# A change to a kernel

A Trainium2 kernel in raw Bass. Each change is traced through the code before it is run; then its result is given, and at the end why.

## The inputs

From the reference program:

~~~python
kernel_name = 'mk_seq_preln_d1_jaxref_r8_92c32f'
~~~

The reference program's inputs, by name, type and shape:

~~~text
L0_attn_x: float32 [16, 256, 128]
L0_attn_norm_w: float32 [128]
L0_attn_op_w: float32 [128, 128]
L0_attn_op_b: float32 [128]
L0_attn_f_in_w: float32 [514, 64]
L0_attn_f_conv_w: float32 [384, 4]
L0_attn_f_conv_b: float32 [384]
L0_attn_f_dt_bias: float32 [2]
L0_attn_f_A_log: float32 [2]
L0_attn_f_D: float32 [2]
L0_attn_f_gnorm_w: float32 [128]
L0_attn_f_outp_w: float32 [64, 128]
L0_attn_b_in_w: float32 [514, 64]
L0_attn_b_conv_w: float32 [384, 4]
L0_attn_b_conv_b: float32 [384]
L0_attn_b_dt_bias: float32 [2]
L0_attn_b_A_log: float32 [2]
L0_attn_b_D: float32 [2]
L0_attn_b_gnorm_w: float32 [128]
L0_attn_b_outp_w: float32 [64, 128]
L0_ffn_gate_w: float32 [64, 128]
L0_ffn_gate_bias: float32 [64]
L0_ffn_Wg: float32 [64, 88, 128]
L0_ffn_Wu: float32 [64, 88, 128]
L0_ffn_Wd: float32 [64, 128, 88]
L0_ffn_Sg: float32 [176, 128]
L0_ffn_Su: float32 [176, 128]
L0_ffn_Sd: float32 [128, 176]
~~~

## The kernel

This version passes the check below. Parts that the changes do not touch are left out, as marked.

~~~python
from contextlib import ExitStack
import concourse.bass as bass
from concourse import mybir
F32 = mybir.dt.float32
F32R = mybir.dt.float32r
ALU = mybir.AluOpType
ACT = mybir.ActivationFunctionType
X = mybir.AxisListType.X
P = 128
B, L, C = 16, 256, 128
T = B * L
HALF = C // 2
JT = L // P
NT = T // P
NHD = 2
HD = 64
LB = L + P
KCONV = 4
E, I, TOPK, NG, TOPG, SCALE = 64, 88, 8, 8, 4, 2.5
# ... lines 20 to 24 left out
TB = 512
NB = T // TB
BT = TB // P
# ... lines 28 to 39 left out
GN = (35, 36)
# ... lines 41 to 43 left out
def bidirectional_mamba_moe(nc, x_d, cols_d, rows_d, inw_d, mo_d, gwt_d, wall_d, const_d, out_d):
    decay_d = nc.dram_tensor("decay_scratch", (2 * NHD, T), F32, kind="Internal").ap()
    x2_d = nc.dram_tensor("x2_scratch", (T, C), F32, kind="Internal").ap()
    with ExitStack() as ctx:
# ... lines 48 to 54 left out
        x3_hi = [sb(f"x3_hi{i}", [P, TB], F32R) for i in range(2)]
        x3_lo = [sb(f"x3_lo{i}", [P, TB], F32R) for i in range(2)]
        h_hi = [sb(f"h_hi{i}", [P, TB], F32R) for i in range(2)]
        h_lo = [sb(f"h_lo{i}", [P, TB], F32R) for i in range(2)]
        gw_hi = sb("gw_hi", [P, E], F32R)
        gw_lo = sb("gw_lo", [P, E], F32R)
        scan_eye = sb("scan_eye", [P, LB])
        ident = scan_eye[:, 0:P]
        tri = sb("tri", [P, NG * NG])
        rows = sb("rows", [P, NROW])
        half_neg = sb("half_neg", [P, NT])
        eps_t = sb("eps_t", [P, BT])
# ... lines 67 to 69 left out
        used = [0]
        def cut(*shape):
            n = 1
            for s in shape:
                n *= s
            at = used[0]
            used[0] += n
            assert used[0] <= ARENA, used[0]
            v = arena[:, at:at + n]
            if len(shape) == 2:
                return v.rearrange("p (a b) -> p a b", a=shape[0])
            if len(shape) == 3:
                return v.rearrange("p (a b c) -> p a b c", a=shape[0], b=shape[1])
            return v
        cols = cut(NCOL)
        wproj = cut(2, 7, P)
        mo_w = cut(2, P)
        dt_all = cut(NT, 2 * NHD)
# ... lines 88 to 109 stand in the diff
        inw = cut(2, 4, HALF)
        xT_pro = cut(2, TB)
        stats = cut(NT, 6)
        mv = cut(NT, 2)
        variance, root, newton, factor = (cut(2, NT) for _ in range(4))
        mo_sb = cut(4, P)
        gwt = cut(E)
        wdt = cut(2 * NHD)
        ea = cut(2 * NHD)
        sp_arg, sp_abs, sp_e, sp_s, sp_s2, sp_p = (wnat[:, 0, i, :] for i in range(6))
        decT = sp_s
        def x_block(n):
            if n in (4, 5):
# ... lines 123 to 154 stand in the diff
        params_in = sem("params_in")
        x_all_in = [sem(f"x_all_in{i}") for i in range(NB)]
        init_done = sem("init_done")
        stats_ready = sem("stats_ready")
# ... lines 159 to 182 left out
        gw_ready = sem("gw_ready")
# ... lines 184 to 187 left out
        t_ready = sem("t_ready")
        stack_ready = sem("stack_ready")
        proj_ready = sem("proj_ready")
        silu_ready = sem("silu_ready")
# ... lines 192 to 202 left out
        msq_ready = sem("msq_ready")
# ... lines 204 to 207 left out
        x2_ready = sem("x2_ready")
        x2_out = [sem(f"x2_out{i}") for i in range(2)]
# ... lines 210 to 212 left out
        mamba_over = sem("mamba_over")
        x2_in = sem("x2_in")
        stat2_ready = sem("stat2_ready")
        mv2_ready = sem("mv2_ready")
        rs2_half = sem("rs2_half")
        rs2_ready = sem("rs2_ready")
        x3_ready = sem("x3_ready")
        x3T_ready = sem("x3T_ready")
        x2T_ready = sem("x2T_ready")
        x3hi_ready = sem("x3hi_ready")
        x2T_copied = sem("x2T_copied")
        x3lo_ready = sem("x3lo_ready")
        logits_ready = sem("logits_ready")
        nexp_ready = sem("nexp_ready")
# ... lines 227 to 229 left out
        rwb_ready = sem("rwb_ready")
# ... lines 231 to 238 left out
        lov_ready = sem("lov_ready")
        down_done = sem("down_done")
        ob_ready = sem("ob_ready")
        out_sent = sem("out_sent")
        block = ctx.enter_context(nc.Block())
        def sequences(eng, body):
            body(0, 0, 0)
            body(1, 0, 1)
            with eng.Fori(0, B // 2 - 2) as k:
                body(k * 2 + 2, k + 1, 0)
                body(k * 2 + 3, k + 1, 1)
            body(14, 7, 0)
            body(15, 7, 1)
        def blocks(eng, body):
            with eng.Fori(0, NB // 2 - 1) as k:
                body(k * 2, 0, True)
# ... lines 255 to 260 stand in the diff
            eng.sem_inc(s, 1)
            eng.wait_ge(s, 5)
        def bc(ap, axis, n):
            v = ap.unsqueeze(axis)
# ... lines 265 to 268 left out
        def _(sp):
            sp.dma_start(cols, cols_d).then_inc(inw_in, 16)
            sp.dma_start(inw, inw_d).then_inc(inw_in, 16)
            x_v = x_d.rearrange("(n p) c -> p n c", p=P)
            for n in range(NB):
                if n >= 6:
                    sp.wait_ge(xproT_ready, n - 5)
                sp.dma_start(x_block(n), x_v[:, BT * n:BT * n + BT, :]).then_inc(x_all_in[n], 16)
                if n == 0:
                    sp.dma_start(scan_eye[:, :], const_d[:, K_SCAN:K_SCAN + LB]).then_inc(eye_in, 16)
                if n == 5:
                    sp.dma_start(rows[:, :], rows_d.partition_broadcast(P).rearrange("p a c -> p (a c)")).then_inc(params_in, 16)
                    sp.dma_start(mo_sb[0:HALF, :, :], mo_d).then_inc(params_in, 16)
                    sp.dma_start(gwt, gwt_d).then_inc(params_in, 16)
                    sp.dma_start(tri[:, :], const_d[:, K_TRI:NK]).then_inc(params_in, 16)
            x_seq = x_d.rearrange("(b j p) c -> p b j c", p=P, j=JT)
            x2_seq = x2_d.rearrange("(b j p) c -> p b j c", p=P, j=JT)
            def load_x(b, par):
                sp.dma_start(xt[par], x_seq[:, bass.ds(b, 1), :, :].rearrange("p o j c -> p (o j) c")).then_inc(x_in[par], 16)
            def load_decay(b, d):
                spans = (((1, 1, L - 1), (L + 1, P + 1, P - 1)), ((0, 0, P - 1), (P, 0, L - 1)))[d]
# ... lines 290 to 295 stand in the diff
            load_x(1, 1)
            sp.wait_ge(decT_copied, 1)
            for r in range(2 * NHD):
                sp.dma_start(decay_d[r, :].rearrange("(n t) -> n t", t=P),
                             decT[r:P - (2 * NHD - 1) + r:2 * NHD, :]).then_inc(dec_out, 16)
            load_w(0, 0)
            load_w(0, 1)
            sp.wait_ge(dec_out, 16 * 2 * NHD)
            sp.wait_ge(pads_ready, 8)
# ... lines 305 to 310 stand in the diff
                        load_w(b, j)
                if not last(b, 2):
                    sp.wait_ge(base_half, b * 2 + 2)
                    sp.wait_ge(u_ready, b * 2 + 2)
                    load_x(b + 2, par)
                if not last(b, 1):
                    for d in range(2):
                        sp.wait_ge(l_ready, b * 2 + d + 1)
                        load_decay(b + 1, d)
                if not (isinstance(b, int) and b == 0):
                    store_x2(b - 1, 1 - par)
            def store_x2(b, par):
                sp.wait_ge(x2_ready, b * 2 + 2)
                sp.dma_start(x2_seq[:, bass.ds(b, 1), :, :].rearrange("p o j c -> p (o j) c"), base[par]).then_inc(x2_out[par], 16)
            sequences(sp, body)
            store_x2(15, 1)
            sp.wait_ge(x2_out[0], 16 * (B // 2))
# ... lines 328 to 338 stand in the diff
                    sp.wait_ge(x3_ready, n * BT + BT)
                    load_x2(n + 1)
                sp.wait_ge(ob_ready, n + 3)
                sp.dma_start(out_blk[:, bass.ds(n, 1), :].rearrange("c o t -> c (o t)"), ob).then_inc(out_sent, 16)
            blocks(sp, out_body)
            sp.wait_ge(out_sent, 16 * NB + 16)
        @block.gpsimd
        def _(pool):
            pool.memset(wnat[:, 0, 6, :], 0.0).then_inc(init_done, 1)
            pool.memset(wnat[:, 1, 6, :], 0.0).then_inc(init_done, 1)
            pool.memset(half_neg[:, :], -0.5).then_inc(init_done, 1)
            pool.memset(ones[:, :], 1.0).then_inc(init_done, 1)
            pool.memset(eps_t[:, :], EPS).then_inc(init_done, 1)
# ... lines 352 to 355 left out
            for n in range(NB):
                pool.wait_ge(mv_ready, n * BT + BT)
                tokens = x_block(n)
                pool.tensor_tensor(tokens, tokens, bc(mv[:, n * BT:n * BT + BT, 0], 2, C), ALU.subtract).then_inc(centered, 1)
            pool.wait_ge(dt_ready, NB)
            for d, (c0, c1_) in enumerate(((0, L), (P - 1, LB - 1))):
                pool.memset(decay[d][:, :, c0:c0 + 1], 0.0).then_inc(pads_ready, 1)
                pool.memset(decay[d][:, :, c1_:c1_ + 1], 0.0).then_inc(pads_ready, 1)
            def y2(b, d):
                pool.wait_ge(y1_ready, b * 2 + d + 1)
                pool.tensor_tensor(yT[d], yT[d], szT[d], ALU.mult).then_inc(y2_ready, 1)
# ... lines 367 to 372 stand in the diff
                pool.tensor_tensor(w_lo[:, at], w_stage[:, j, :], w_hi[:, at].bitcast(F32), ALU.subtract).then_inc(wlo_ready, 1)
            def body(b, half, par):
                start = isinstance(b, int) and b == 0
                if not start:
# ... lines 377 to 382 stand in the diff
                low_part(b, 1)
                y2(b, 0)
            sequences(pool, body)
            y2(15, 1)
            rms_factor(15)
# ... lines 388 to 399 stand in the diff
                pool.wait_ge(lop_ready, q + 1)
                pool.tensor_tensor(h_t[c % 2][:, 0:HS], a_t[c % 2][:, 0:HS], s_t[c % 2][:, 0:HS], ALU.mult).then_inc(hp_ready, 1)
            hidden(0, 0)
            def blk(n, par, more):
                for c in range(NC):
                    q = n * NC + c
                    if more and c == 8:
                        rstd2(n + 1)
# ... lines 408 to 410 left out
                    pool.tensor_tensor(h_lo[c % 2][:, 0:HS], h_t[c % 2][:, 0:HS], h_hi[c % 2][:, 0:HS].bitcast(F32), ALU.subtract).then_inc(lop_ready, 1)
            blocks(pool, blk)
        @block.scalar
        def _(act):
            act.wait_ge(inw_in, 32)
            act.wait_ge(init_done, 2)
            for g in range(3):
                for pair in range(2):
                    for s in range(2):
                        k = CW[1] + KCONV * g + TAPS[1][pair][s]
                        act.activation(wnat[:, 1, 2 * g + pair, HALF * s:HALF * s + HALF], inw[:, 1, 1 + g, :],
                                       ACT.Copy, scale=cols[:, k:k + 1])
            act.activation(wnat[:, 1, 6, HALF:P], inw[:, 1, 0, :], ACT.Copy).then_inc(wnat1_ready, 1)
            for i in range(4):
                act.wait_ge(wT_ready, i + 1)
                lo, hi = 4 * i, min(4 * i + 4, 14)
                for m in range(lo, hi):
                    d, s = m // 7, m % 7
                    ins = act.activation(wproj[:, d, s, :], bank[i][:, (m - lo) * P:(m - lo + 1) * P],
                                         ACT.Copy, scale=cols[:, NWS[d]:NWS[d] + 1])
                ins.then_inc(wT_copied, 1)
            for n in range(NB):
# ... lines 433 to 435 left out
                act.activation(xT_pro[:, n % 2, :], bank[4 + n % 2][:, :], ACT.Copy).then_inc(xproT_copied, 1)
# ... lines 437 to 440 left out
            act.activation(ea, rows[:, ROW_ALOG:ROW_ALOG + 2 * NHD], ACT.Exp).then_inc(ea_ready, 1)
            act.activation(gw_hi[:, :], gwt, ACT.Copy).then_inc(gw_ready, 1)
            act.wait_ge(mo_ready, 1)
            for d in range(2):
                ins = act.activation(mo_w[:, d, :], bank[7][:, d * P:d * P + P], ACT.Copy,
                                     scale=cols[:, GN[d]:GN[d] + 1])
            ins.then_inc(mo_copied, 1)
            act.wait_ge(abs_ready, 1)
            act.activation(sp_e, sp_abs, ACT.Exp, scale=-1.0).then_inc(e_ready, 1)
            act.wait_ge(pads_ready, 4)
            def stacks(b, par):
                act.wait_ge(t_ready, b + 1)
                f, r = stack[par]
                T0, T1 = bank[4][:, 0:L], bank[4][:, L:2 * L]
                act.activation(f[0:HALF, 2:2 + L], T0[0:HALF, :], ACT.Copy).then_inc(stack_ready, 1)
                act.activation(f[HALF:P, 3:3 + L], T0[HALF:P, :], ACT.Copy).then_inc(stack_ready, 1)
                act.activation(r[HALF:P, 0:L], T1[HALF:P, :], ACT.Copy).then_inc(stack_ready, 1)
                act.activation(r[0:HALF, 0:L - 1], T1[0:HALF, 1:L], ACT.Copy).then_inc(stack_ready, 1)
            def silus(b, d):
                start = isinstance(b, int) and b == 0
# ... lines 461 to 468 left out
                act.activation(xT[d], p0[:, 0:L], ACT.Silu, bias=bias[:, 0:1]).then_inc(silu_ready, 1)
                act.activation(bT[d], p0[:, L:2 * L], ACT.Silu, bias=bias[:, 1:2]).then_inc(silu_ready, 1)
                act.wait_ge(proj_ready, b * 4 + 2 * d + 2)
                act.activation(cT[d], p1[:, 0:L], ACT.Silu, bias=bias[:, 2:3]).then_inc(silu_ready, 1)
                act.activation(szT[d], p1[:, L:2 * L], ACT.Silu).then_inc(silu_ready, 1)
            def squares(b, d):
                act.wait_ge(y2_ready, b * 2 + d + 1)
                if not (isinstance(b, int) and b == 0):
                    act.wait_ge(ssq_ready, b)
                act.activation(ysqT[d], yT[d], ACT.Square).then_inc(ysq_ready, 1)
            def residual(b, half, par):
                if isinstance(b, int) and b == 0:
                    act.wait_ge(norm_ready, 1)
                act.wait_ge(x_in[par], half * 16 + 16)
                if not (isinstance(b, int) and b < 2):
                    act.wait_ge(x2_out[par], half * 16)
# ... lines 485 to 490 stand in the diff
            stacks(0, 0)
            act.wait_ge(arg_ready, 1)
            act.activation(sp_arg, sp_abs, ACT.Exp, scale=-1.0).then_inc(dec_ready, 1)
            act.wait_ge(decT_ready, 1)
            act.activation(decT, bank[7][:, L:L + P], ACT.Copy).then_inc(decT_copied, 1)
            def body(b, half, par):
                start = isinstance(b, int) and b == 0
                silus(b, 0)
                if not start:
                    squares(b - 1, 0)
                if not last(b, 1):
                    if not start:
                        act.wait_ge(proj_ready, b * 4)
                    stacks(b + 1, 1 - par)
                if not start:
                    squares(b - 1, 1)
# ... lines 507 to 537 stand in the diff
                for c in range(NC):
                    q = n * NC + c
                    if more:
                        if c == 14:
                            x3_high(n + 1, 1 - par)
                        if c == 15:
                            x2_copy(n + 1, 1 - par)
                        if c == 20:
                            gate_exp(n + 1)
# ... lines 547 to 553 left out
                    act.activation(h_hi[c % 2][:, :], h_t[c % 2], ACT.Copy).then_inc(hhi_ready, 1)
            blocks(act, blk)
        @block.vector
        def _(dve):
# ... lines 558 to 563 left out
            def normed(b, half, par):
                dve.wait_ge(x_in[par], half * 16 + 16)
                for j in range(JT):
                    src = bc(xt[par][:, j, :].rearrange("p (d c) -> p d c", d=2), 2, 2)
                    i = b * JT + j
                    dve.tensor_scalar(u2[:, j, :].rearrange("p (d r c) -> p d r c", d=2, r=2), src,
                                      factors[:, bass.ds(i * 2, 1)], factors[:, bass.ds(i * 2 + 1, 1)],
                                      ALU.subtract, ALU.mult).then_inc(u_ready, 1)
# ... lines 572 to 580 left out
            dve.tensor_scalar(wdt, cols[:, WDT:WDT + 2 * NHD], cols[:, NWN:NWN + 1], None, ALU.mult).then_inc(wdt_ready, 1)
# ... lines 582 to 593 left out
            dve.scalar_tensor_tensor(variance[:, 1, :], variance[:, 0, :], EPS, var, ALU.mult, ALU.add).then_inc(variance_ready, 1)
# ... lines 595 to 627 left out
            dve.wait_ge(gw_ready, 1)
            dve.tensor_tensor(gw_lo[:, :], gwt, gw_hi[:, :].bitcast(F32), ALU.subtract).then_inc(gw_ready, 1)
            def scan(b, d):
                if not (isinstance(b, int) and b == 0):
                    dve.wait_ge(y_ready, b * 2 + d - 1)
                else:
                    dve.wait_ge(pads_ready, 8)
                dve.wait_ge(decay_in[d], b * 32 + 32)
                way = slice(None, None, 1 if d == 0 else -1)
                for h in range(NHD):
                    ins = dve.tensor_tensor_scan(lmask[d][:, h, way], decay[d][:, h, way], scan_eye[:, way],
                                                 0.0, ALU.mult, ALU.add)
                ins.then_inc(l_ready, 1)
            def xdt_step(b, d):
                dve.wait_ge(xtok_ready, b * 2 + d + 1)
                if not (isinstance(b, int) and b == 0):
                    dve.wait_ge(y_ready, b * 2 + d - 1)
                dtv = dt_all.rearrange("p (b j) h -> p b j h", j=JT)[:, bass.ds(b, 1), :, NHD * d:NHD * d + NHD]
                dtv = dtv.rearrange("p o j h -> p (o j) h")
                dve.tensor_tensor(xdt[d], bank[5][:, 0:L].rearrange("p (j h c) -> p j h c", j=JT, h=NHD),
                                  bc(dtv, 3, HD), ALU.mult).then_inc(xdt_ready, 1)
            def m_step(b, d):
                dve.wait_ge(g_ready, b * 2 + d + 1)
                dve.wait_ge(l_ready, b * 2 + d + 1)
                dve.tensor_tensor(lmask[d], bc(bank[6][:, 0:LB], 1, NHD), lmask[d], ALU.mult).then_inc(m_ready, 1)
            def y1(b, d):
                dve.wait_ge(y_ready, b * 2 + d + 1)
                dve.wait_ge(silu_ready, b * 8 + 4 * d + 1)
                if not (isinstance(b, int) and b == 0):
                    dve.wait_ge(out_ready, b)
                    dve.wait_ge(ysq_ready, b * 2)
                dve.scalar_tensor_tensor(yT[d], xT[d], cols[:, DCOL[d]:DCOL[d] + 1], bank[7][:, 0:L],
                                         ALU.mult, ALU.add).then_inc(y1_ready, 1)
            def mean_square(b):
                dve.wait_ge(ssq_ready, b + 1)
                dve.wait_ge(x2_ready, b * 2)
                dve.tensor_scalar(rms, bank[7][:, L:L + 2 * JT], 1.0 / C, EPS, ALU.mult, ALU.add).then_inc(msq_ready, 1)
            def x2_step(b, par):
                dve.wait_ge(out_ready, b + 1)
                dve.wait_ge(rms_ready, b + 1)
                dve.wait_ge(base_ready, b + 1)
                for d in range(2):
                    for j in range(JT):
                        m = d * JT + j
                        dve.scalar_tensor_tensor(base[par][:, j, :], bank[4][:, m * P:m * P + P], rms[:, m:m + 1],
                                                 base[par][:, j, :], ALU.mult, ALU.add)\
# ... lines 674 to 707 stand in the diff
                r = n * ROUTE
                def rlink(k, ins):
                    ins.then_inc(route_link, 1)
                    dve.wait_ge(route_link, r + k)
                ch = choice.rearrange(g8, g=NG)
                if piece == 0:
                    dve.wait_ge(nexp_ready, n + 1)
                    rlink(1, dve.tensor_scalar(choice, nexp, 1.0, None, ALU.add))
                    rlink(2, dve.reciprocal(scores, choice))
                    rlink(3, dve.tensor_tensor(choice, scores, bc(rows[:, ROW_GB:ROW_GB + E], 1, BT), ALU.add))
                elif piece == 1:
# ... lines 719 to 722 left out
                elif piece == 2:
# ... lines 724 to 727 left out
                elif piece == 3:
                    rlink(12, dve.tensor_tensor(t3b, t2l[:, :, 0:1], t2l[:, :, 1:2], ALU.max))
                    rlink(13, dve.tensor_tensor(t3b, t3a, t3b, ALU.max))
                    rlink(14, dve.tensor_tensor(gs, t3h, t3b, ALU.add))
                elif piece == 4:
# ... lines 733 to 738 left out
                elif piece == 5:
                    rlink(17, dve.tensor_tensor(cmp2, cmp2, bc(tri[:, :], 1, BT), ALU.mult))
                    rlink(18, dve.tensor_tensor(cmp1, cmp1, cmp2, ALU.add))
                elif piece == 6:
                    rlink(19, dve.tensor_reduce(rank, cmp1.rearrange("p t (g o) -> p t g o", g=NG), X, ALU.add))
# ... lines 744 to 747 left out
                elif piece == 8:
# ... lines 749 to 751 left out
                elif piece == 9:
# ... lines 753 to 755 left out
                elif piece == 10:
                    rlink(24, dve.tensor_tensor(wsel, repl, masked, ALU.not_equal))
                    rlink(25, dve.tensor_tensor(wsel, wsel, scores, ALU.mult))
                elif piece == 11:
                    rlink(26, dve.tensor_reduce(den, wsel, X, ALU.add))
                    rlink(27, dve.tensor_scalar(den, den, 1e-20, None, ALU.add))
                    rlink(28, dve.reciprocal(den, den))
                elif piece == 12:
                    rlink(29, dve.tensor_scalar(den, den, SCALE, None, ALU.mult))
                    rlink(30, dve.tensor_tensor(wsel, wsel, bc(den, 2, E), ALU.mult))
                elif piece == 13:
                    if not (isinstance(n, int) and n == 0):
                        dve.wait_ge(rwT_ready, n)
                    rlink(31, dve.tensor_copy(rwp[:, :, 0:E], wsel))
                    dve.tensor_copy(rwp[:, :, E:2 * E], wsel).then_inc(rwp_ready, 1)
            def stats2(n, t0, t1):
                if t0 == 0:
                    dve.wait_ge(x2_in, n * 16 + 16)
                for t in range(t0, t1):
                    dve.bn_stats(st2[:, t, :], x2t[:, t, :]).then_inc(stat2_ready, 1)
            def aggr2(n):
                for t in range(BT):
                    dve.bn_aggr(mv2[:, t, :], st2[:, t, :]).then_inc(mv2_ready, 1)
            def x3_step(n, t0, t1):
                if t0 == 0:
                    dve.wait_ge(rs2_ready, n + 1)
                for t in range(t0, t1):
                    dve.tensor_scalar(x3t[:, t, :], x2t[:, t, :], mv2[:, t, 0:1], rs2[:, 1, t:t + 1],
# ... lines 784 to 790 stand in the diff
                    if c % NC == 0:
                        dve.wait_ge(rwb_ready, n + 1)
                    dve.tensor_tensor(a_t[c % 2], bank[2 + c % 2][:, :], rwb[par], ALU.mult).then_inc(a_ready, 1)
                else:
                    dve.tensor_copy(a_t[c % 2], bank[2 + c % 2][:, :]).then_inc(a_ready, 1)
            def hidden(q, c):
                dve.wait_ge(a_ready, q + 1)
# ... lines 798 to 810 stand in the diff
            def step(n, c, par, more):
                q = n * NC + c
                if more:
                    if c in (5, 6):
                        stats2(n + 1, 2 * (c - 5), 2 * (c - 5) + 2)
                    if c == 7:
                        dve.wait_ge(stat2_ready, n * BT + 2 * BT)
                    if c in (10, 11):
                        x3_step(n + 1, 2 * (c - 10), 2 * (c - 10) + 2)
                    if c == 16:
                        x3_low(n + 1, 1 - par)
                    if 22 <= c < 36:
                        route(n + 1, c - 22)
                if more or c + 1 < NC:
                    hidden(q + 1, c + 1)
                if more and c == 7:
                    aggr2(n + 1)
                dve.wait_ge(hhi_ready, q + 1)
                dve.tensor_tensor(h_lo[c % 2][:, HS:TB], h_t[c % 2][:, HS:TB], h_hi[c % 2][:, HS:TB].bitcast(F32), ALU.subtract).then_inc(lov_ready, 1)
# ... lines 830 to 837 left out
            def blk(n, par, more):
# ... lines 839 to 841 left out
                dve.wait_ge(x2T_copied, n + 1)
                dve.wait_ge(out_sent, n * 16 + 16)
                dve.tensor_tensor(ob, bank[4 + par][:, :], x2T[par], ALU.add).then_inc(ob_ready, 1)
            blocks(dve, blk)
        @block.tensor
        def _(pe):
            pe.wait_ge(eye_in, 16)
            for i in range(4):
                lo, hi = 4 * i, min(4 * i + 4, 14)
# ... lines 851 to 875 left out
            def decays_turned():
                pe.wait_ge(dec_ready, 1)
                pe.transpose(bank[7][:, L:L + P], sp_arg, ident).then_inc(decT_ready, 1)
            def tokensT(b):
# ... lines 880 to 884 left out
                ins.then_inc(t_ready, 1)
            def proj(b, d, par):
                pe.wait_ge(stack_ready, b * 4 + 4)
                if not (isinstance(b, int) and b == 0):
                    pe.wait_ge(silu_ready, b * 8 + 4 * d - 4)
# ... lines 890 to 905 left out
            def scores_of(b, d):
                pe.wait_ge(silu_ready, b * 8 + 4 * d + 3)
# ... lines 908 to 914 left out
                if d == 0:
                    pe.matmul(G[:, 0:L], bT[d][:, 0:P], cT[d][:, 0:L], start=True, stop=True)
                    ins = pe.matmul(G[:, L:LB], bT[d][:, P:L], cT[d][:, P:L], start=True, stop=True)
                else:
                    pe.matmul(G[:, 0:P], bT[d][:, 0:P], cT[d][:, 0:P], start=True, stop=True)
                    ins = pe.matmul(G[:, P:LB], bT[d][:, P:L], cT[d][:, 0:L], start=True, stop=True)
                ins.then_inc(g_ready, 1)
            def y_of(b, d):
                pe.wait_ge(m_ready, b * 2 + d + 1)
                pe.wait_ge(xdt_ready, b * 2 + d + 1)
                if d or not (isinstance(b, int) and b == 0):
                    pe.wait_ge(y1_ready, b * 2 + d)
                if not (isinstance(b, int) and b == 0):
                    pe.wait_ge(msq_ready, b)
                for h in range(NHD):
# ... lines 930 to 932 left out
                    m0 = m[:, 0:L] if d == 0 else m[:, P:LB]
                    m1 = m[:, L:LB] if d == 0 else m[:, 0:P]
# ... lines 935 to 938 left out
            def out_of(b):
# ... lines 940 to 946 left out
                if not (isinstance(b, int) and b == 0):
                    pe.wait_ge(x2_ready, b * 2)
                if not last(b, 2):
                    pe.wait_ge(stack_ready, b * 4 + 12)
                for d in range(2):
                    for j in range(JT):
                        m = d * JT + j
# ... lines 954 to 959 stand in the diff
                if not last(b, 1):
                    if not start:
                        pe.wait_ge(x2_ready, b * 2 - 2)
                    pe.wait_ge(stack_ready, b * 4 + 4)
                    tokensT(b + 1)
                if not start:
                    y_of(b - 1, 1)
                proj(b, 1, par)
# ... lines 968 to 978 stand in the diff
            def w(kind, c):
                at = (kind * NC + c) * P
                return w_hi[:, at:at + P], w_lo[:, at:at + P]
            def three(o, wk, hi, lo, first, final):
# ... lines 983 to 1012 stand in the diff
                for t in range(BT):
                    ins = pe.transpose(bank[7][:, t * P:t * P + P], rwp[:, t, :], ident)
                ins.then_inc(rwT_ready, 1)
            def gate_up(c, odd, par):
# ... lines 1017 to 1027 stand in the diff
            def blk(n, par, more):
                for c in range(NC):
# ... lines 1030 to 1036 stand in the diff
                            turn_rw(n + 1)
                    if more or c + LAG < NC:
                        pe.wait_ge(s_ready, q + 2)
                        pe.wait_ge(a_ready, q + 2)
                        gate_up((c + LAG) % NC, (c + LAG) % 2, par if c + LAG < NC else 1 - par)
                    if c == 0:
                        pe.wait_ge(ob_ready, n + 1)
                    pe.wait_ge(lop_ready, q + 3)
                    pe.wait_ge(lov_ready, q + 3)
# ... lines 1046 to 1048 left out
def kernel(**inputs):
# ... lines 1050 to 1060 left out
    for d, p in enumerate(("f_", "b_")):
# ... lines 1062 to 1066 left out
        for h in range(NHD):
            cols[HD * h:HD * h + HD, DCOL[d]] = at(p + "D")[h]
        cols[:, GN[d]] = at(p + "gnorm_w")
        cols[own, WDT + NHD * d:WDT + NHD * d + NHD] = at(p + "in_w")[4 * P:, :].T
        inw[:, d] = at(p + "in_w")[:4 * P].reshape(4, P, HALF).transpose(1, 0, 2)
        rows[0, ROW_DTB + NHD * d:ROW_DTB + NHD * d + NHD] = at(p + "dt_bias")
# ... lines 1073 to 1079 left out
    for k, (routed, shared) in enumerate((("Wg", "Sg"), ("Wu", "Su"))):
# ... lines 1081 to 1102 left out
~~~

## The check

Each version is built for the chip and then run in the instruction-level simulator with its race detector on. The run must end, and the outputs must be finite and agree with the reference within bounds. A version can fail by a data race, a semaphore race, a deadlock, NaN or inf, wrong values, a read of memory that it has not written, or a refusal by the build. The simulator fills memory that was never written with NaN and refuses most reads of bytes that still belong to an earlier tile.

## Change 1, to the kernel above

~~~diff
--- before.py
+++ after.py
@@ -88,22 +88,31 @@
         c1 = cut(NT)
         c2 = cut(NT)
         mean_rms = cut(NT, 2)
+        at_xt = used[0]
         xt = [cut(JT, C) for _ in range(2)]
         base = [cut(JT, C) for _ in range(2)]
+        at_u2 = used[0]
         u2 = cut(JT, 2 * C)
+        at_stack = used[0]
         stack = [[cut(L + 4) for _ in range(2)] for _ in range(2)]
         szT1 = cut(L)
         shared = used[0]
         decay = [cut(NHD, LB) for _ in range(2)]
+        at_ysqT = used[0]
         ysqT = [cut(L) for _ in range(2)]
+        at_lmask = used[0]
         lmask = [cut(NHD, LB) for _ in range(2)]
         szT = [cut(L), szT1]
+        at_xT = used[0]
         xT = [cut(L) for _ in range(2)]
+        at_bT = used[0]
         bT = [cut(L) for _ in range(2)]
         cT = [cut(L) for _ in range(2)]
+        at_xdt = used[0]
         xdt = [cut(JT, NHD, HD) for _ in range(2)]
         yT = [cut(L) for _ in range(2)]
         rms = cut(2 * JT)
+        mamba_end = used[0]
         used[0] = shared
         x_ring = cut(4 * BT, C)
         wnat = cut(2, 7, P)
@@ -123,32 +132,55 @@
                 return w_stage[:, n - 4, 0:BT * C].rearrange("p (j c) -> p j c", j=BT)
             at = (n % 6) * BT
             return x_ring[:, at:at + BT, :]
-        used[0] = 0
-        s_t = [cut(TB) for _ in range(2)]
-        a_t = [cut(TB) for _ in range(2)]
-        h_t = [cut(TB) for _ in range(2)]
-        rwb = [cut(TB) for _ in range(2)]
-        x2T = [cut(TB) for _ in range(2)]
+        used[0] = at_u2
         x2t = cut(BT, C)
+        used[0] = at_stack
         x3t = cut(BT, C)
-        ob = cut(TB)
-        st2 = cut(BT, 6)
-        mv2 = cut(BT, 2)
-        rs2 = cut(2, BT)
+        used[0] = shared
         nexp = cut(BT, E)
         scores = cut(BT, E)
         choice = cut(BT, E)
         masked = cut(BT, E)
         repl = cut(BT, E)
         wsel = cut(BT, E)
+        assert used[0] <= at_ysqT
+        used[0] = at_bT
         t1h, t1l = cut(BT * NG, 4), cut(BT * NG, 4)
         t2h, t2a, t2b, t2l = (cut(BT * NG, 2) for _ in range(4))
         t3h, t3a, t3b, gs = (cut(BT * NG, 1) for _ in range(4))
+        assert used[0] <= at_xdt
+        used[0] = at_lmask
         cmp1, cmp2 = cut(BT, NG * NG), cut(BT, NG * NG)
         rank = cut(BT, NG)
         m8 = cut(BT, 8)
         den = cut(BT)
+        used[0] = at_lmask + NHD * LB
         rwp = cut(BT, 2 * E)
+        used[0] = mamba_end
+        st2 = cut(BT, 6)
+        mv2 = cut(BT, 2)
+        rs2 = cut(2, BT)
+        used[0] = 0
+        s_t = [cut(TB) for _ in range(2)]
+        a_t = [cut(TB) for _ in range(2)]
+        assert used[0] <= at_xt
+        used[0] = at_xt
+        h0 = cut(TB)
+        h1 = cut(TB)
+        h_t = [h0, h1]
+        assert used[0] <= at_u2
+        used[0] = at_stack + TB
+        rwb0 = cut(TB)
+        used[0] = at_ysqT
+        rwb = [rwb0, cut(TB)]
+        assert used[0] <= at_lmask
+        used[0] = at_xT
+        x2T0 = cut(TB)
+        assert used[0] <= at_bT
+        used[0] = at_xdt
+        x2T = [x2T0, cut(TB)]
+        ob = cut(TB)
+        assert used[0] <= mamba_end
         bank = [ctx.enter_context(nc.psum_tensor(f"bank{i}", [P, 512], F32)) for i in range(8)]
         eye_in = sem("eye_in")
         inw_in = sem("inw_in")
@@ -255,6 +287,10 @@
                 body(k * 2 + 1, 1, True)
             body(NB - 2, 0, True)
             body(NB - 1, 1, False)
+        def x3_bank(n):
+            return 0 if isinstance(n, int) and n == 0 else 6
+        def logit_bank(n):
+            return 1 if isinstance(n, int) and n == 0 else 6
         def last(b, n):
             return isinstance(b, int) and b >= B - n
         def barrier(eng, s):
@@ -290,6 +326,9 @@
                 for col, t, n in spans:
                     src = decay_d[NHD * d:NHD * d + NHD, bass.ds(b * L + t, n)].partition_broadcast(P)
                     sp.dma_start(decay[d][:, :, col:col + n], src).then_inc(decay_in[d], 16)
+            x2_blk = x2_d.rearrange("(n j p) c -> p n j c", p=P, j=BT)
+            def load_x2(n):
+                sp.dma_start(x2t, x2_blk[:, bass.ds(n, 1), :, :].rearrange("p o j c -> p (o j) c")).then_inc(x2_in, 16)
             def load_w(b, j):
                 sp.dma_start(w_stage[:, j, :], wall_d[:, bass.ds(b * (2 * WSTEP) + j * WSTEP, WSTEP)]).then_inc(w_in[j], 16)
             load_x(0, 0)
@@ -305,6 +344,11 @@
             load_decay(0, 0)
             load_decay(0, 1)
             def body(b, half, par):
+                if isinstance(b, int) and b == B - 1:
+                    sp.wait_ge(t_ready, B)
+                    sp.wait_ge(x2_out[0], 16)
+                    sp.wait_ge(x2_out[1], 16)
+                    load_x2(0)
                 if not (isinstance(b, int) and b == 0):
                     for j in range(2):
                         sp.wait_ge(wlo_ready, b * 2 + j - 1)
@@ -328,11 +372,7 @@
             sp.wait_ge(x2_out[1], 16 * (B // 2))
             sp.sem_inc(out_sent, 16)
             barrier(sp, mamba_over)
-            x2_blk = x2_d.rearrange("(n j p) c -> p n j c", p=P, j=BT)
             out_blk = out_d.rearrange("c (n t) -> c n t", t=TB)
-            def load_x2(n):
-                sp.dma_start(x2t, x2_blk[:, bass.ds(n, 1), :, :].rearrange("p o j c -> p (o j) c")).then_inc(x2_in, 16)
-            load_x2(0)
             def out_body(n, par, more):
                 if more:
                     sp.wait_ge(x2T_ready, n + 1)
@@ -367,6 +407,11 @@
             def rms_factor(b):
                 pool.wait_ge(msq_ready, b + 1)
                 pool.tensor_tensor(rms, rms, half_neg[:, 0:2 * JT], ALU.pow).then_inc(rms_ready, 1)
+            def rstd2(n):
+                pool.wait_ge(mv2_ready, n * BT + BT)
+                pool.tensor_tensor(rs2[:, 0, :], mv2[:, :, 1], eps_t[:, :], ALU.add).then_inc(rs2_half, 1)
+                pool.wait_ge(rs2_half, n + 1)
+                pool.tensor_tensor(rs2[:, 1, :], rs2[:, 0, :], half_neg[:, 0:BT], ALU.pow).then_inc(rs2_ready, 1)
             def low_part(b, j):
                 pool.wait_ge(whi_ready, b * 2 + j + 1)
                 at = bass.ds(b * (2 * WSTEP) + j * WSTEP, WSTEP)
@@ -377,6 +422,8 @@
                     y2(b - 1, 1)
                 pool.wait_ge(base_half, b * 2 + 2)
                 pool.tensor_tensor(base[par], base[par], bc(rows[:, ROW_OPB:ROW_OPB + C], 1, JT), ALU.add).then_inc(base_ready, 1)
+                if isinstance(b, int) and b == B - 1:
+                    rstd2(0)
                 low_part(b, 0)
                 if not start:
                     rms_factor(b - 1)
@@ -388,12 +435,6 @@
             pool.sem_inc(lop_ready, 2)
             pool.wait_ge(rms_ready, B)
             barrier(pool, mamba_over)
-            def rstd2(n):
-                pool.wait_ge(mv2_ready, n * BT + BT)
-                pool.tensor_tensor(rs2[:, 0, :], mv2[:, :, 1], eps_t[:, :], ALU.add).then_inc(rs2_half, 1)
-                pool.wait_ge(rs2_half, n + 1)
-                pool.tensor_tensor(rs2[:, 1, :], rs2[:, 0, :], half_neg[:, 0:BT], ALU.pow).then_inc(rs2_ready, 1)
-            rstd2(0)
             def hidden(q, c):
                 pool.wait_ge(a_ready, q + 1)
                 pool.wait_ge(s_ready, q + 1)
@@ -485,6 +526,16 @@
                 for j in range(JT):
                     act.activation(base[par][:, j, :], xt[par][:, j, :], ACT.Identity, bias=c2[:, bass.ds(b * JT + j, 1)],
                                    scale=c1[:, bass.ds(b * JT + j, 1)]).then_inc(base_half, 1)
+            def x3_high(n, par):
+                act.wait_ge(x3T_ready, n + 1)
+                act.activation(x3_hi[par][:, :], bank[x3_bank(n)][:, :], ACT.Copy).then_inc(x3hi_ready, 1)
+            def x2_copy(n, par):
+                act.wait_ge(x2T_ready, n + 1)
+                act.wait_ge(ob_ready, n + 1)
+                act.activation(x2T[par], bank[7][:, :], ACT.Copy).then_inc(x2T_copied, 1)
+            def gate_exp(n):
+                act.wait_ge(logits_ready, n + 1)
+                act.activation(nexp, bank[logit_bank(n)][:, 0:BT * E].rearrange("p (a b) -> p a b", a=BT), ACT.Exp, scale=-1.0).then_inc(nexp_ready, 1)
             def high_part(b, j):
                 act.wait_ge(w_in[j], b * 16 + 16)
                 act.activation(w_hi[:, bass.ds(b * (2 * WSTEP) + j * WSTEP, WSTEP)], w_stage[:, j, :], ACT.Copy).then_inc(whi_ready, 1)
@@ -507,31 +558,22 @@
                 residual(b, half, par)
                 high_part(b, 0)
                 silus(b, 1)
+                if isinstance(b, int) and b == B - 1:
+                    x3_high(0, 0)
                 high_part(b, 1)
             sequences(act, body)
             squares(15, 0)
+            gate_exp(0)
             squares(15, 1)
             act.wait_ge(ysq_ready, 2 * B)
             barrier(act, mamba_over)
-            def x3_high(n, par):
-                act.wait_ge(x3T_ready, n + 1)
-                act.activation(x3_hi[par][:, :], bank[6][:, :], ACT.Copy).then_inc(x3hi_ready, 1)
-            def x2_copy(n, par):
-                act.wait_ge(x2T_ready, n + 1)
-                act.wait_ge(ob_ready, n + 1)
-                act.activation(x2T[par], bank[7][:, :], ACT.Copy).then_inc(x2T_copied, 1)
-            def gate_exp(n):
-                act.wait_ge(logits_ready, n + 1)
-                act.activation(nexp, bank[6][:, 0:BT * E].rearrange("p (a b) -> p a b", a=BT), ACT.Exp, scale=-1.0).then_inc(nexp_ready, 1)
             def rw_copy(n, par):
                 act.wait_ge(rwT_ready, n + 1)
                 act.activation(rwb[par], bank[7][:, :], ACT.Copy).then_inc(rwb_ready, 1)
             def silu(q, c):
                 act.wait_ge(gate_ready, q + 1)
                 act.activation(s_t[c % 2], bank[c % 2][:, :], ACT.Silu).then_inc(s_ready, 1)
-            x3_high(0, 0)
             x2_copy(0, 0)
-            gate_exp(0)
             rw_copy(0, 0)
             silu(0, 0)
             def blk(n, par, more):
@@ -674,34 +716,6 @@
                            .then_inc(x2_half if d == 0 else x2_ready, 1)
                     if d == 0:
                         dve.wait_ge(x2_half, b * 2 + 2)
-            dve.wait_ge(t_ready, 1)
-            normed(1, 0, 1)
-            def body(b, half, par):
-                start = isinstance(b, int) and b == 0
-                scan(b, 0)
-                if not start:
-                    y1(b - 1, 1)
-                scan(b, 1)
-                xdt_step(b, 0)
-                m_step(b, 0)
-                if not start:
-                    mean_square(b - 1)
-                xdt_step(b, 1)
-                m_step(b, 1)
-                if not start:
-                    x2_step(b - 1, 1 - par)
-                y1(b, 0)
-                if not last(b, 2):
-                    dve.wait_ge(t_ready, b + 2)
-                    normed(b + 2, half + 1, par)
-            sequences(dve, body)
-            y1(15, 1)
-            mean_square(15)
-            x2_step(15, 1)
-            dve.sem_inc(ob_ready, 2)
-            dve.sem_inc(lov_ready, 2)
-            dve.wait_ge(x2_ready, 2 * B)
-            barrier(dve, mamba_over)
             ROUTE = 31
             g8 = "p t (g e) -> p (t g) e"
             def route(n, piece):
@@ -784,7 +798,50 @@
                                       ALU.subtract, ALU.mult).then_inc(x3_ready, 1)
             def x3_low(n, par):
                 dve.wait_ge(x3hi_ready, n + 1)
-                dve.tensor_tensor(x3_lo[par][:, :], bank[6][:, :], x3_hi[par][:, :].bitcast(F32), ALU.subtract).then_inc(x3lo_ready, 1)
+                dve.tensor_tensor(x3_lo[par][:, :], bank[x3_bank(n)][:, :], x3_hi[par][:, :].bitcast(F32), ALU.subtract).then_inc(x3lo_ready, 1)
+            dve.wait_ge(t_ready, 1)
+            normed(1, 0, 1)
+            def body(b, half, par):
+                start = isinstance(b, int) and b == 0
+                final = isinstance(b, int) and b == B - 1
+                scan(b, 0)
+                if not start:
+                    y1(b - 1, 1)
+                scan(b, 1)
+                if final:
+                    stats2(0, 0, BT)
+                xdt_step(b, 0)
+                m_step(b, 0)
+                if final:
+                    dve.wait_ge(stat2_ready, BT)
+                    aggr2(0)
+                if not start:
+                    mean_square(b - 1)
+                if final:
+                    x3_step(0, 0, BT)
+                xdt_step(b, 1)
+                m_step(b, 1)
+                if not start:
+                    x2_step(b - 1, 1 - par)
+                if final:
+                    x3_low(0, 0)
+                y1(b, 0)
+                if not last(b, 2):
+                    dve.wait_ge(t_ready, b + 2)
+                    normed(b + 2, half + 1, par)
+            sequences(dve, body)
+            for piece in range(14):
+                if piece == 2:
+                    y1(15, 1)
+                if piece == 6:
+                    mean_square(15)
+                if piece == 9:
+                    x2_step(15, 1)
+                route(0, piece)
+            dve.sem_inc(ob_ready, 2)
+            dve.sem_inc(lov_ready, 2)
+            dve.wait_ge(x2_ready, 2 * B)
+            barrier(dve, mamba_over)
             def weigh(n, q, c, par):
                 dve.wait_ge(up_ready, q + 1)
                 if c % NC < RC:
@@ -798,13 +855,6 @@
                 dve.wait_ge(s_ready, q + 1)
                 dve.wait_ge(lov_ready, q + 1)
                 dve.tensor_tensor(h_t[c % 2][:, HS:TB], a_t[c % 2][:, HS:TB], s_t[c % 2][:, HS:TB], ALU.mult).then_inc(hv_ready, 1)
-            stats2(0, 0, 4)
-            dve.wait_ge(stat2_ready, BT)
-            aggr2(0)
-            x3_step(0, 0, 4)
-            x3_low(0, 0)
-            for piece in range(14):
-                route(0, piece)
             weigh(0, 0, 0, 0)
             weigh(0, 1, 1, 0)
             hidden(0, 0)
@@ -954,6 +1004,31 @@
                         ins = pe.matmul(bank[4][:, m * P:m * P + P], yT[d][:, j * P:j * P + P], mo_w[:, d, :], start=True, stop=True)
                 ins.then_inc(out_ready, 1)
             tokensT(0)
+            def turn_x2(n):
+                pe.wait_ge(x2_in, n * 16 + 16)
+                if not (isinstance(n, int) and n == 0):
+                    pe.wait_ge(rwb_ready, n)
+                for t in range(BT):
+                    ins = pe.transpose(bank[7][:, t * P:t * P + P], x2t[:, t, :], ident)
+                ins.then_inc(x2T_ready, 1)
+            def turn_x3(n):
+                pe.wait_ge(x3_ready, n * BT + BT)
+                if not (isinstance(n, int) and n == 0):
+                    pe.wait_ge(nexp_ready, n)
+                for t in range(BT):
+                    ins = pe.transpose(bank[x3_bank(n)][:, t * P:t * P + P], x3t[:, t, :], ident)
+                ins.then_inc(x3T_ready, 1)
+            def logits(n, par):
+                pe.wait_ge(x3lo_ready, n + 1)
+                pe.wait_ge(gw_ready, 2)
+                for t in range(BT):
+                    o = bank[logit_bank(n)][:, t * E:t * E + E]
+                    hi, lo = x3_hi[par][:, t * P:t * P + P], x3_lo[par][:, t * P:t * P + P]
+                    pe.matmul(o, hi, gw_hi[:, :], start=True, stop=False)
+                    pe.matmul(o, lo, gw_hi[:, :], start=False, stop=False)
+                    pe.matmul(o, hi, gw_lo[:, :], start=False, stop=False)
+                    ins = pe.matmul(o, lo, gw_lo[:, :], start=False, stop=True)
+                ins.then_inc(logits_ready, 1)
             def body(b, half, par):
                 start = isinstance(b, int) and b == 0
                 proj(b, 0, par)
@@ -968,11 +1043,17 @@
                 scores_of(b, 0)
                 if not start:
                     out_of(b - 1)
+                if isinstance(b, int) and b == B - 1:
+                    pe.wait_ge(silu_ready, b * 8 + 4)
+                    turn_x3(0)
                 scores_of(b, 1)
                 y_of(b, 0)
             sequences(pe, body)
             y_of(15, 1)
+            logits(0, 0)
             out_of(15)
+            pe.wait_ge(msq_ready, B)
+            turn_x2(0)
             pe.sem_inc(down_done, 2)
             pe.wait_ge(out_ready, B)
             barrier(pe, mamba_over)
@@ -983,30 +1064,6 @@
                 pe.matmul(o, wk[0], hi, start=first, stop=False)
                 pe.matmul(o, wk[1], hi, start=False, stop=False)
                 return pe.matmul(o, wk[0], lo, start=False, stop=final)
-            def turn(n):
-                pe.wait_ge(x2_in, n * 16 + 16)
-                if not (isinstance(n, int) and n == 0):
-                    pe.wait_ge(rwb_ready, n)
-                for t in range(BT):
-                    ins = pe.transpose(bank[7][:, t * P:t * P + P], x2t[:, t, :], ident)
-                ins.then_inc(x2T_ready, 1)
-                pe.wait_ge(x3_ready, n * BT + BT)
-                if not (isinstance(n, int) and n == 0):
-                    pe.wait_ge(nexp_ready, n)
-                for t in range(BT):
-                    ins = pe.transpose(bank[6][:, t * P:t * P + P], x3t[:, t, :], ident)
-                ins.then_inc(x3T_ready, 1)
-            def logits(n, par):
-                pe.wait_ge(x3lo_ready, n + 1)
-                pe.wait_ge(gw_ready, 2)
-                for t in range(BT):
-                    o = bank[6][:, t * E:t * E + E]
-                    hi, lo = x3_hi[par][:, t * P:t * P + P], x3_lo[par][:, t * P:t * P + P]
-                    pe.matmul(o, hi, gw_hi[:, :], start=True, stop=False)
-                    pe.matmul(o, lo, gw_hi[:, :], start=False, stop=False)
-                    pe.matmul(o, hi, gw_lo[:, :], start=False, stop=False)
-                    ins = pe.matmul(o, lo, gw_lo[:, :], start=False, stop=True)
-                ins.then_inc(logits_ready, 1)
             def turn_rw(n):
                 pe.wait_ge(rwp_ready, n + 1)
                 pe.wait_ge(x2T_copied, n + 1)
@@ -1017,11 +1074,9 @@
                 hi, lo = x3_hi[par][:, :], x3_lo[par][:, :]
                 three(bank[2 + odd][:, :], w(1, c), hi, lo, True, True).then_inc(up_ready, 1)
                 three(bank[odd][:, :], w(0, c), hi, lo, True, True).then_inc(gate_ready, 1)
-            turn(0)
-            logits(0, 0)
-            turn_rw(0)
             gate_up(0, 0, 0)
             gate_up(1, 1, 0)
+            turn_rw(0)
             pe.wait_ge(s_ready, 1)
             pe.wait_ge(a_ready, 1)
             gate_up(2, 0, 0)
@@ -1030,7 +1085,8 @@
                     q = n * NC + c
                     if more:
                         if c == 12:
-                            turn(n + 1)
+                            turn_x2(n + 1)
+                            turn_x3(n + 1)
                         if c == 18:
                             logits(n + 1, 1 - par)
                         if c == 39:
~~~

### Trace

1. Hunks in order.
   - Arena: marks added; x2t moves onto u2, x3t onto stack, the six route buffers onto decay, t1h..gs onto bT/cT, cmp1..den onto lmask[0], rwp onto lmask[1], st2/mv2/rs2 after `mamba_end`. s_t, a_t, h_t, rwb, x2T and ob are placed again.
   - `x3_bank`/`logit_bank`: banks 0 and 1 for block 0, else 6.
   - SP: load_x2(0) moves to the start of body 15 with waits on t_ready and x2_out.
   - Pool: rstd2(0) goes into body 15.
   - ACT: x3_high(0,0) goes into body 15; gate_exp(0) goes between squares(15,0) and squares(15,1).
   - DVE: stats2, aggr2, x3_step and x3_low for block 0 go into body 15; route(0) is interleaved with y1(15,1), mean_square(15), x2_step(15).
   - PE: turn splits into turn_x2 and turn_x3; turn_x3(0) goes into body 15, logits(0,0) and turn_x2(0) into the tail; turn_rw(0) follows two gate_up calls.

2. Sizes, in floats per partition. u2 = 2·256 = 512 = x2t. stack = 4·260 = 1040. x3t is stack offsets 0..511, within stack[0] (0..519); rwb0 is 512..1023. decay = 2·768 = 1536, and the six route buffers are 6·256 = 1536, meeting `at_ysqT` exactly. t1h..gs total 256+256+128 = 640 of the 1024 in bT+cT. cmp1..den total 256+256+32+32+4 = 580 of 768; rwp 512 of 768. xt+base = 1024 = h_t. x2T0 = 512 = xT; x2T[1] = xdt; ob = yT. s_t+a_t = 2048, below at_xt since wproj+mo_w+dt_all+c1+c2+mean_rms alone is 2304. All the asserts hold.

3. Does mamba_end+40 exceed ARENA? The Mamba part after `shared` is 1536+512+1536+256+5·512+4 = 6404, so 6444 with the statistics. The prologue part is 2048+1792+512+1024+192+64+256+512+64+8 = 6472, which already fits. The 40 floats lie over gwt (6400..6463). gwt is read by ACT's gw_hi copy and DVE's gw_lo; `dve.wait_ge(gw_ready, 1)` covers the first and DVE's wait on x2_in, behind t_ready 16, the second, before any st2 write. Pool's rs2 write follows mv2_ready. Closed.

4. load_x2(0): are u2 and x2_d ready? normed(15) in DVE body 13 is the last write of u2; tokensT(15) in PE body 14 the last read, and it raises t_ready to 16. SP waits `t_ready, B`. Block 0 is tokens 0..511, sequences 0 and 1, stored by store_x2(0,0) and store_x2(1,1). Could x2_out[0] reach 16 by mixed increments of stores 0 and 2? The Trainium skill's DMA page warns of two in-flight DMAs sharing a semaphore. Store 2 needs x2_ready 6, hence base of sequence 2, hence residual's `act.wait_ge(x2_out[par], half * 16)` with half 1. Store 0 has ended by then; store 1 against store 3 is the same. The value 16 belongs to the right store.

5. Could SP's new waits hang? tokensT(15) needs x2_ready 26 (DVE body 13) and load_x(15) from SP body 13, nothing from SP body 15. The later load_w(15) and store_x2(14) come after, and nobody feeding t_ready 16 needs them. Closed.

6. Body 15 on the five queues. DVE: scan, y1(14,1), scan, stats2(0) on x2_in 16, xdt/m_step(15,0) on PE scores_of(15,0), aggr2(0) → mv2_ready 4. Pool: y2(14,1), base add, rstd2(0) on mv2_ready 4; its predecessors need ACT residual(15), which waits x2_out[1] 112 from store 13 in SP body 14. No ring. DVE mean_square(14) needs out_of(14), which PE issues before turn_x3(0); then x3_step on rs2_ready 1 gives x3_ready 4. PE turn_x3(0) also waits silu_ready 124, which ACT silus(15,0) gives first thing. ACT silus(15,1) and high_part(15,0) precede x3_high(0,0), so PE scores_of(15,1) and Pool low_part(15,0) get their inputs. Pool rms_factor(14) waits msq_ready 15, then x2_step(14) runs. x3_low waits x3hi_ready 1, obtained from turn_x3. low_part(15,1) waits high_part(15,1), after x3_high. It drains.

7. Does x3t destroy a live stack? stacks(14,0) and proj(14,*) are the last users of stack[0]. x3_step follows mean_square(14), whose `ssq_ready, b + 1` = 15 comes from PE after proj(14). Sequence 15 uses stack[1] from offset 520. Closed at 512 ≤ 520.

8. Banks 0 and 1. proj(b,d) waits silu_ready of the same d one sequence back, so each d owns a bank pair; the lines naming p0 and p1 are left out. turn_x3(0) waits 15·8+4 = 124, all four silus of (15,0), consistent with banks 0 and 1 belonging to d = 0. ACT reads bank 0 on x3T_ready, DVE on x3hi_ready, so no two engines meet there. logits writes bank 1 after x3lo_ready. gate_up(0) and (1) write 0..3 after the barrier; ACT passes it on `ysq_ready, 2 * B`, after gate_exp in ACT's strict FIFO, and DVE after x3_low.

9. The tail. PE: y_of(15,1), logits, out_of(15), wait msq_ready 16, turn_x2. ACT: squares(15,0) on y2_ready 31, gate_exp on logits_ready, squares(15,1). DVE: route pieces 0 and 1 on nexp_ready, y1(15,1), …, mean_square(15) before piece 6, x2_step(15) before piece 9. y_of(15,1) needs y1_ready 31 and m_ready 32, both in body 15. squares(15,1) needs y1(15,1), which needs only nexp_ready before it. out_of(15) needs squares(15,1); mean_square(15) follows. msq_ready 16 then releases both Pool and turn_x2. No cycle.

10. Are route's overlays free that early? nexp lies on decay[0]: scan(15,0) precedes x3_low, which precedes logits and gate_exp. bT, cT and lmask are read by scores_of(15,*) and y_of(15,*), all before logits on PE; the Trainium skill's TensorE page states matmuls complete in program order, so nexp_ready proves those reads finished. y1(15,1) still reads xT and writes yT, which no route buffer covers; x2_step's rms sits below st2. Closed.

11. turn_x2(0) into bank 7: y1(15,1) and mean_square(15) have read it by msq_ready 16, as DVE is FIFO. ACT reads it only after x2T_ready.

12. At the barrier, DVE may still be writing rwp. The first writers after it touch x2t (u2, by SP's load_x2(1)), x2T0 (xT), s_t, a_t and rwb0 (stack), then h_t (xt/base). None overlaps lmask[1] or wsel; rwp's reader waits rwp_ready. h_t over base[1] is safe through SP's x2_out waits before its barrier.

13. Main loop start. PE: gate_up(0), gate_up(1), turn_rw(0), wait s_ready 1. ACT: x2_copy, rw_copy, silu. turn_rw needs x2T_copied and rwp_ready only; rw_copy follows, then silu on gate_ready 1, and weigh on rwb_ready 1. It drains. For later n, n+1 is an expression or an int above 0, so bank 6 is used throughout; bank 6's last Mamba reader, m_step(15,1), is before the barrier.

14. Weighing. Every moved helper is defined before its first call, and counts of x2_in, x3_ready, stat2_ready and rs2_ready are unchanged. The riskiest access is turn_x3(0) writing bank 0 during Mamba, closed by `pe.wait_ge(silu_ready, b * 8 + 4)` as far as printed lines show. No fault was found; the remaining risk lies in left-out bank lines. The forecast is a pass.

Verdict before the run: it passes the check (chance of passing: 86 in 100).

### Result

The version passed the check.

## Why change 1 passed

A near version deadlocked:

~~~text
DeadlockException: Deadlock detected!
simulate(): machine quiescent with 26 timeline(s) still parked — deadlock:
  core 0 I-2267: parked on SemWait { wait: SyncWait { sync_type: semaphore, id: 178, ant_name: Some("x3T_ready"), wait_mode: sem_ge_imm, wait_value: Some(1), wait_reg: None }, receive_overhead_ns: 8 }
  core 0 I-254: parked on SemWait { wait: SyncWait { sync_type: semaphore, id: 164, ant_name: Some("x2_ready"), wait_mode: sem_ge_imm, wait_value: Some(30), wait_reg: None }, receive_overhead_ns: 0 }
[cut]
~~~

From that version to this one:

~~~diff
--- before.py
+++ after.py
@@ -345,4 +345,9 @@
             load_decay(0, 1)
             def body(b, half, par):
+                if isinstance(b, int) and b == B - 1:
+                    sp.wait_ge(t_ready, B)
+                    sp.wait_ge(x2_out[0], 16)
+                    sp.wait_ge(x2_out[1], 16)
+                    load_x2(0)
                 if not (isinstance(b, int) and b == 0):
                     for j in range(2):
@@ -359,9 +364,4 @@
                 if not (isinstance(b, int) and b == 0):
                     store_x2(b - 1, 1 - par)
-                if isinstance(b, int) and b == B - 1:
-                    sp.wait_ge(t_ready, B)
-                    sp.wait_ge(x2_out[0], 16)
-                    sp.wait_ge(x2_out[1], 16)
-                    load_x2(0)
             def store_x2(b, par):
                 sp.wait_ge(x2_ready, b * 2 + 2)
@@ -423,10 +423,10 @@
                 pool.wait_ge(base_half, b * 2 + 2)
                 pool.tensor_tensor(base[par], base[par], bc(rows[:, ROW_OPB:ROW_OPB + C], 1, JT), ALU.add).then_inc(base_ready, 1)
+                if isinstance(b, int) and b == B - 1:
+                    rstd2(0)
                 low_part(b, 0)
                 if not start:
                     rms_factor(b - 1)
                 low_part(b, 1)
-                if isinstance(b, int) and b == B - 1:
-                    rstd2(0)
                 y2(b, 0)
             sequences(pool, body)
@@ -818,8 +818,8 @@
                 if not start:
                     mean_square(b - 1)
+                if final:
+                    x3_step(0, 0, BT)
                 xdt_step(b, 1)
                 m_step(b, 1)
-                if final:
-                    x3_step(0, 0, BT)
                 if not start:
                     x2_step(b - 1, 1 - par)
~~~

It could most easily have hung in body 15. The rule, from the code: each engine issues its queue in order, so no wait may stand ahead of work that feeds it.

`load_x2(0)` now heads SP's body. DVE's `stats2(0, 0, BT)` waits `x2_in` 16 from that load, and `x2_step(14)` stands later in the same DVE body. In the near version the load followed `store_x2(14)`, which waits `x2_ready` 30, supplied by that `x2_step`. The ring is SP store, DVE step, `stats2`, load behind the store. The message's `x2_ready` 30 is likely that store, and `x3T_ready` 1 is ACT's `x3_high(0, 0)`, starved downstream.

By the code the other moves break two more rings, which that run did not reach (each alone not run). Pool's `rstd2(0)` stood after `low_part(15,1)`, which needs `high_part(15,1)`, behind `x3_high(0, 0)`, which needs `x3_step` and so `rstd2(0)`. DVE's `x3_step` stood after `m_step(15,1)`, which waits `g_ready` 32 from `scores_of(15,1)`, behind `turn_x3(0)`, which waits `x3_ready` 4.

On a chip. No chip run of this version is shown, and a pass in the simulator leaves that open.

The trace in hindsight. The forecast was right. Steps 5 and 6 decided it: SP's load precedes `store_x2(14)`, and the five queues drain with `rstd2(0)` and `x3_step` early. The three rings are avoided there but not named as rings.

Step 9 says `y1(15,1)` "needs only nexp_ready before it". Its own lines also wait `y_ready` 32, `silu_ready` 125, `out_ready` 15 and `ysq_ready` 30; all are met without a ring.

Step 8 rested on left-out lines for which banks `p0` and `p1` are, and steps 6 and 7 on the left-out source of `ssq_ready`. In the simulator, the pass settles the doubt over bank 0 and over the arena overlays.

To carry over. When next-phase work is moved into the last trip of in-order queues, check for each moved wait that its producer does not stand, on its own queue, behind something that needs later work on the waiting queue.
